# Cross-attention, layer norms and a two-expert-per-token mixture of experts

A Trainium2 kernel in raw Bass, and a series of changes to it. Each change is traced through the code, then its result is given.

`stage_order` builds one list of steps, and the sync, tensor, scalar, vector and gpsimd programs each walk that list and run the steps named in their own `stages`. Attention works on 64 batches in 16 chunks, and router steps then scatter token rows into per-expert areas of `xs` through `SW`. The expert phase runs 39 blocks of 512 rows: `BX`, `BW1` and `BW2` load, `BT` prepares a block, `M1` and `M2` are the two layers, and `YC`, `YT` and `SA` turn, weight and scatter the result into `ys`. The closing `YL` and `YA` steps load the two result rows of each token, add the residual and store the output. Semaphore counts order the engines; `pace` ties the gpsimd scatters to the count of finished `M1` steps at their place in the list.

## The inputs

The reference program's inputs, by name, type and shape:

~~~text
x: float32 [64, 128, 128]
ctx_768: float32 [64, 77, 96]
L0_xattn_q_w: float32 [128, 128]
L0_xattn_q_b: float32 [128]
L0_xattn_kv_w: float32 [96, 256]
L0_xattn_kv_b: float32 [256]
L0_xattn_proj_w: float32 [128, 128]
L0_xattn_proj_b: float32 [128]
L0_ffn_gamma: float32 [128]
L0_ffn_beta: float32 [128]
L0_ffn_router_w: float32 [8, 128]
L0_ffn_W1: float32 [8, 128, 512]
L0_ffn_W2: float32 [8, 512, 128]
~~~

## The kernel

This version passes the check below. Parts that the changes do not touch are left out, as marked.

~~~python
from contextlib import ExitStack
import concourse.bass as bass
from concourse import mybir
F = mybir.dt.float32
R = mybir.dt.float32r
U32 = mybir.dt.uint32
ALU = mybir.AluOpType
ACT = mybir.ActivationFunctionType
AX = mybir.AxisListType
NB, S, D = 64, 128, 128
CS, CD = 77, 96
H, HD = 16, 8
E, FF = 8, 512
BLK = 512
NBLK = (2 * NB * S + E * (BLK - 1)) // BLK
AREA = NB * S + BLK
K1 = 18
NYO = 8
ROW = 144
NC = NB // 4
TC = 4 * S
KC = 4 * CS
SCALE = float(HD) ** -0.5
EPS = 1e-5
TEMP = 1.5
N_LDW, N_LDV, N_CV = 6 * 16, 13 * 16, 15
SLOTS = "SC0 Pv2 ST0 ON SC1 Pv3 ST1 MT SC2 ST2 PR Pu0 OT SC3 ST3 Pu1"
class Sems:
    def __init__(self, nc, ctx):
        self.nc, self.ctx, self.made = nc, ctx, {}
    def __getitem__(self, name):
        if name not in self.made:
            self.made[name] = self.ctx.enter_context(self.nc.semaphore("s_" + name))
        return self.made[name]
class Waiter:
    def __init__(self, eng, sems):
        self.eng, self.sems, self.met = eng, sems, {}
    def wait_ge(self, name, value):
        if value > self.met.get(name, 0):
            self.met[name] = value
            self.eng.wait_ge(self.sems[name], value)
def stage_order():
    at = lambda c, *names: [(n, c) for n in names] if 0 <= c < NC else []
    gap = lambda n: [None] * n
    def front(c0, i):
        c, n = c0 + 1, c0 + 2
        if i == 0:
            return at(c, "CT", "CH", "CL", "XT", "XP")
        if i == 1:
            return at(c, "KP", "QP", "KH") + at(n, "LX") + at(c, "KL", "QH", "QL") + [None]
        if i == 2:
            two = [("KG", c, 0), ("KG", c, 1), ("KG", c, 2), ("KG", c, 3), ("QG", c, 0), ("QG", c, 1)]
            return (two if 0 <= c < NC else []) + at(n, "A0", "A1", "A2") + (at(n, "WP") if n == 0 else [])
        two = [("QG", c, 2), ("QG", c, 3)]
        return (two if 0 <= c < NC else []) + at(c, "VP") + at(n, "XH")
    def norms(c):
        return (at(c, "B0", "B1", "B2") + gap(5) + at(c, "B3") + gap(9) + at(c, "C0", "C1", "C2") + gap(5) + at(c, "C3")
                + at(c, "XR") + gap(12) + at(c, "XS", "ZT") + gap(4) + at(c, "ZH", "ZL"))
    def router(c):
        return (at(c, "RT") + gap(6) + at(c, "LT") + gap(1) + at(c, "LS") + gap(2) + at(c, "LE") + gap(3)
                + [("TP", c, k) for k in range(13)] + gap(1) + at(c, "RK") + gap(2) + [("TP", c, k) for k in range(13, 17)])
    def rows(c):
        out = []
        for j in range(8):
            out += [("SW", c, j)] + gap(5 if c < NC - 4 else 2)
        return out
    def table(k):
        return ([("TA", k, j) for j in range(13)] + gap(3) + [("TM", k), ("TE", k)] + [("TA", k, j) for j in range(13, 18) if k == 1])
    def counted(c):
        i = COUNTED.index(c)
        return ([("PD",)] if c == NC - 1 else []) + [("TN", i, j) for j in range(3)] + {NC - 4: table(1), NC - 1: table(2)}.get(c, [])
    tails = [[], [], [], []]
    out, blocks = [], False
    scatters = []
    def put(step):
        if step:
            out.append(step)
            if step[:1] == ("TP",) and step[2] == 16:
                if blocks:
                    scatters.extend(("SW", step[1], j) for j in range(8))
                else:
                    tails[2] += gap(3) + rows(step[1])
            if step[:1] == ("TP",) and step[2] == 13 and step[1] in COUNTED:
                tails[3] += counted(step[1])
    def go():
        for steps in tails:
            put(steps.pop(0) if steps else None)
    ok = lambda b: 0 <= b < NB
    for t in range(-8, NB + 4):
        c0, i = divmod(t, 4)
        if i == 1 and 0 <= c0 - 2 < NC:
            tails[0] += norms(c0 - 2)
        if i == 1 and 0 <= c0 - 3 < NC:
            tails[1] += router(c0 - 3)
        if t >= 4 and t % 6 == 4 and t // 6 < E:
            put(("WL", t // 6))
        if t >= 5 and t % 6 in (5, 0) and (t - 5) // 6 < E:
            put(("WS", (t - 5) // 6, 0 if t % 6 == 5 else 1))
        near = front(c0, i)
        steps = []
        if t % 2 == 1 and ok(t + 1):
            put(("KD", (t + 1) // 2))
        if t % 2 == 0 and ok(t):
            steps.append(("QD", t // 2))
        of = {"SC": ("SC", t), "ST": ("ST", t - 2), "Pv": ("PV", t - 3), "Pu": ("PV", t - 2), "ON": ("ON", t - 4),
              "MT": ("MT", t - 1), "PR": ("PR", t - 4), "OT": ("OT", t - 3)}
        for s in SLOTS.split():
            name, b = of[s[:2]]
            if ok(b):
                steps.append((name, b, int(s[2:])) if s[2:] else (name, b))
        n = max(len(steps), 1)
        fed = 0
        for k in range(n):
            if k < len(steps):
                put(steps[k])
            while near and fed < len(near) * (k + 1) // n:
                put(near[fed])
                fed += 1
            go()
        for step in near[fed:]:
            put(step)
    tails[1] += gap(max(len(tails[0]) - len(tails[1]), 0) + 3) + router(NC - 2)
    tails[0] += norms(NC - 1)
    tails[1] += gap(max(len(tails[0]) - len(tails[1]), 0) + 5) + router(NC - 1)
    blocks = True
    scatters += [step for step in tails[2] if step]
    tails[2] = []
    results = []
    for step in expert_steps():
        put(step)
        if step[0] in ("M1", "M2"):
            go()
            go()
        if step[0] == "YT":
            results += [("SA", step[1], q) for q in range(4)]
        if step[0] == "M1":
            late = step[1] >= 10 and step[2] == 3
            for _ in range(2 if late else 1):
                if scatters:
                    put(scatters.pop(0))
                elif results and step[1] >= 2 + results[0][1]:
                    put(results.pop(0))
        if step[0] == "YT" and step[1] == NBLK - 1:
            for step in results:
                put(step)
    return out
COUNTED = (7, 11, 12, 15)
BANKED = ("XT", "QP", "CT", "KP", "QG", "KG", "VP", "MT", "OT", "ON", "PR", "ZT", "RT", "LT", "RK", "TM")
def bank_uses(order):
    uses, taken, n, late = {}, [0, 0, 0], 0, False
    for step in order:
        late = late or step[0] == "BT"
        if step[0] in BANKED:
            k = 2 if late else n % 3
            uses[step] = (k, taken[k])
            taken[k] += 1
            n += 1
    return uses, taken
LAG = 3
FIRST_SUM = 29
def expert_steps():
    out = [("BX", 0), ("BW1", 0), ("BW2", 0), ("BX", 1), ("BW1", 1), ("BW2", 1), ("BX", 2), ("BW1", 2), ("BW2", 2), ("BT", 0)]
    rest = list(range(NC))
    loaded = added = 0
    for k in range(4 * NBLK + LAG + 4):
        u, f = divmod(k, 4)
        if u < NBLK:
            out.append(("M1", u, f))
            if f == 3 and u + 3 < NBLK:
                out.append(("BW1", u + 3))
        if f == 0 and 0 <= u - 2 < NBLK:
            out.append(("YT", u - 2))
        if f == 1 and u + 1 < NBLK:
            out.append(("BT", u + 1))
        k2 = k - LAG
        if 0 <= k2 < 4 * NBLK:
            u2, f2 = divmod(k2, 4)
            out.append(("M2", u2, f2))
            if f2 == 3:
                out.append(("YC", u2))
                if u2 + 3 < NBLK:
                    out.append(("BW2", u2 + 3))
        if f == 1 and u >= 2 and rest:
            out.append(("RL", rest.pop(0)))
        if f == 2 and u + 3 < NBLK:
            out.append(("BX", u + 3))
        if f == 0 and FIRST_SUM <= u < NBLK:
            if loaded > added:
                out.append(("YA", added))
                added += 1
            out.append(("YL", loaded))
            loaded += 1
    for c in range(loaded, NC):
        out.append(("YL", c))
        out.append(("YA", c - 1))
    return out + [("YA", NC - 1)]
def xattn_moe(nc, x, ctx_in, qw, qb, kw, kb, vw, vb, pw, pb, gam, bet, rwT, W1, W2, ident, sel, one24, iota, cst, tok, spare, out):
    st = ExitStack()
    with st:
        sems = Sems(nc, st)
        def tile(ctx, name, shape, dt=F, n=1):
            ts = [ctx.enter_context(nc.sbuf_tensor(f"{name}_{i}" if n > 1 else name, shape, dt)) for i in range(n)]
            return ts[0] if n == 1 else ts
        xs = nc.dram_tensor("xs", (E * AREA + (E - 1) * BLK, ROW), F, kind="Internal").ap()
        wsd = nc.dram_tensor("wsd", (E, 4, 128, 512), F, kind="Internal").ap()
        ys = nc.dram_tensor("ys", (2 * NB * S + (2 * E - 1) * BLK, D), F, kind="Internal").ap()
        res = nc.dram_tensor("res", (NB, S, D), F, kind="Internal").ap()
        xn = tile(st, "xn", [128, TC], F, 2)
        tri = tile(st, "tri", [128, 128])
        ones = tile(st, "ones", [128, 128])
        tri24 = tile(st, "tri24", [128, 24, 24])
# ... lines 212 to 264 left out
        left = tile(st, "left", [128, 2, 16])
        tab = tile(st, "tab", [128, NBLK, 10])
        padi = tile(st, "padi", [128, 8], U32)
        offi = tile(st, "offi", [128, NBLK], U32)
# ... lines 269 to 291 left out
        P = tile(sa, "P", [CS, 4 * S], F, 4)
# ... lines 293 to 318 left out
        pt = lambda name, n: [st.enter_context(nc.psum_tensor(f"{name}{i}", [128, 512], F)) for i in range(n)]
# ... lines 320 to 334 left out
        def bank(*step):
            s, n = uses[step]
            return pm[s], f"pm{s}", n
        def freed(*step):
            s, n = uses[step]
            return f"pm{s}", n + 1
# ... lines 341 to 344 left out
        def _(eng):
            w = Waiter(eng, sems)
            def load(dst, src, name):
                eng.dma_start(dst, src).then_inc(sems[name], 16)
            def x_load(c):
                load(xin[c % 4][:, :, :], x[4 * c:4 * c + 4].rearrange("b n d -> n b d"), f"lx{c % 4}")
            def c_load(c):
                load(cin[c % 3][:, :, :], ctx_in[4 * c:4 * c + 4].rearrange("b m d -> m b d"), f"lc{c % 3}")
            def LX(c):
                if c >= 4:
                    w.wait_ge(*freed("PR", 4 * (c - 4) + 3))
# ... lines 356 to 361 left out
            def sel_load(g):
                w.wait_ge("c_sel", g - 1)
                load(stg[g % 2][:, :, :], sel[:, 4 * g - 8:4 * g - 4, :], f"ld_sel{g % 2}")
            def XT(c):
                if c == 0:
                    sel_load(2)
                    sel_load(3)
            def KD(p):
                c, i, s = p // 2, 2 * (p % 2), p % 2
                for g in range(4):
# ... lines 372 to 375 left out
                for j in range(4):
                    load(kd[s][32 * j:32 * j + 32, :, :, j, :].rearrange("p i g m -> p (i g) m").bitcast(F),
                         kc[c % 2][32 * j:32 * j + 32, i:i + 2, :, :].rearrange("p i g m -> p (i g) m").bitcast(F), f"kd{s}")
            def QD(p):
                c, i, s = p // 2, 2 * (p % 2), p % 2
                for g in range(4):
# ... lines 382 to 385 left out
                for j in range(4):
                    load(qd[s][32 * j:32 * j + 32, :, :, j, :].rearrange("p i g m -> p (i g) m").bitcast(F),
                         qc[c % 2][32 * j:32 * j + 32, i:i + 2, :, :].rearrange("p i g m -> p (i g) m").bitcast(F), f"qd{s}")
            def MT(b):
                p = b // 2
                w.wait_ge(*freed("MT", b))
                w.wait_ge(f"qd{p % 2}", 64 * (p // 2 + 1))
                load(qd[p % 2][24:25, b % 2, :, :, :].rearrange("p g j n -> p (g j) n").bitcast(F), nm[b % 2][:, :].bitcast(F),
                     f"nm{b % 2}")
            def XS(c):
                w.wait_ge("xr", 4 * c + 4)
                load(res[4 * c:4 * c + 4].rearrange("b n d -> n b d"), xr[c % 2][:, :, :], f"sx{c % 2}")
            def WL(e_):
                s = e_ % 2
                w.wait_ge("wlo", 2 * (e_ - 1))
                load(wr[s][:, 0, :], W1[e_], f"wr{s}")
                load(wr[s][:, 1, :].rearrange("p (k d) -> p k d", k=4), W2v[e_], f"wr{s}")
            def WS(e_, k):
                if k:
                    w.wait_ge("wlo", 2 * e_ + 2)
                    load(wsd[e_].rearrange("a p w -> p a w"), ws[:, :, :].bitcast(F), "wst")
            def many(src, lo, hi, top):
                return list(nc.values_load_multi_w_load_instructions(src[0:1, lo:hi], engines=[mybir.EngineType.SP], min_val=0,
                                                                     max_val=top)[1])
            def PD():
                w.wait_ge("padi", 1)
                for at in many(padi, 0, E, E * AREA - BLK):
                    load(xs[bass.ds(at, BLK), :].rearrange("(p q) w -> p (q w)", p=128),
                         spare[0:BLK, :].rearrange("(p q) w -> p (q w)", p=128), "pads")
            at_row, at_exp = {}, {}
            def BX(u):
                if u not in at_row:
                    w.wait_ge("tab", 1 if u < K1 else 2)
                    top = min(u + 4, K1 if u < K1 else NBLK)
                    at_row.update(zip(range(u, top), many(offi, u, top, E * AREA + (E - 2) * BLK)))
                    at_exp.update(zip(range(u, top), many(ebi, u, top, E - 1)))
                    for s in range(2):
                        w.wait_ge(f"sw{s}", 128 * ((NC - 2 - s) // 2 if u < K1 else NC // 2))
                    if u >= K1:
                        w.wait_ge("pads", 16 * (E + 1))
                if u == 1:
# ... lines 427 to 429 left out
                load(flat(xb[u % 3]), xs[bass.ds(at_row[u], BLK), :].rearrange("(p q) w -> p (q w)", p=128), f"xb{u % 3}")
            def BW1(u):
                w.wait_ge("wst", 16 * E)
                w.wait_ge("wlo", 2 * E)
                w.wait_ge("M1", 4 * (u - 2))
                if u == 1:
                    w.wait_ge(*freed("PR", NB - 1))
                load(w1[u % 3].bitcast(F), wsd[bass.ds(at_exp[u], 1), 0:2].rearrange("e a p w -> p (e a) w"), f"w1{u % 3}")
            def BW2(u):
                w.wait_ge("M2", 4 * (u - 2))
                load(w2[u % 3].bitcast(F), wsd[bass.ds(at_exp[u], 1), 2:4].rearrange("e a p w -> p (e a) w"), f"w2{u % 3}")
            def RL(c):
                w.wait_ge(*freed("PR", NB - 1))
                w.wait_ge(f"sx{c % 2}", 16 * (c // 2 + 1))
                load(rr[:, c, :], lines(rows_res, c), "rr")
            def YL(c):
                k = c % 4
                w.wait_ge(f"so{k}", 16 * (c // 4))
                last = K1 + 7 if c < 8 else K1 + 12 if c < 12 else NBLK - 1
                for s in range(NYO):
                    w.wait_ge(f"ys{s}", 64 * ((last - s) // NYO + 1))
                load(y0[k][:, :], lines(ys[0:NB * S], c), f"cb{k}")
                load(y1[k][:, :], lines(ys[NB * S:2 * NB * S], c), f"cb{k}")
            x_load(0)
            load(idf[:, :], ident, "ld_id")
            c_load(0)
            for dst, src in ((wst[:, 0, :], qw), (wst[0:CD, 1, :], kw), (wst[:, 2, 0:8], rwT), (cols[:, 0:1], qb),
                             (cols[:, 1:2], kb), (cols[:, 4:5], one24)):
                load(dst, src, "ld_w")
            for g in range(2):
                load(stg[g][:, :, :], sel[:, 8 + 4 * g:12 + 4 * g, :], f"ld_sel{g}")
            for dst, src in ((vwf[:, :], vw), (pwf[:, :], pw), (vbb[:, :], vb), (pbb[:, :], pb), (cols[:, 2:3], gam),
                             (cols[:, 3:4], bet), (iot[:, :, :], iota), (tri[:, :], cst[:, 0:128]),
                             (flat(tri24), cst[:, 128:704]), (places[:, :], cst[:, 704:713]),
                             (eo2[:, :], cst[:, 713:738]), (pair[0][:, 1, :], cst[:, 738:754]), (pair[1][:, 1, :], cst[:, 738:763])):
                load(dst, src, "ld_v")
            load(tokf[0][:, :], tok, "ld_t")
            load(xs[E * AREA:, :].rearrange("(p q) w -> p (q w)", q=4), spare[BLK:, :].rearrange("(p q) w -> p (q w)", q=4), "pads")
            w.wait_ge("ld_t", 16)
            stages = {"LX": LX, "XT": XT, "KD": KD, "QD": QD, "MT": MT, "XS": XS, "WL": WL, "WS": WS, "PD": PD, "BX": BX, "BW1": BW1, "BW2": BW2, "RL": RL, "YL": YL}
            for name, *at in order:
                if name in stages:
                    stages[name](*at)
            for k in range(4):
                w.wait_ge(f"so{k}", 16 * (NC // 4))
        @block.tensor
        def _(eng):
            w = Waiter(eng, sems)
            def three(dst, wh, wl, xh_, xl, name):
                eng.matmul(dst, wl, xh_, start=True, stop=False)
                eng.matmul(dst, wh, xh_, start=False, stop=False)
                eng.matmul(dst, wh, xl, start=False, stop=True).then_inc(sems[name], 1)
            def XT(c):
                w.wait_ge("ld_id", 16)
                w.wait_ge("xh", 4 * c + 4)
                t, s, n = bank("XT", c)
                w.wait_ge(s, n)
                for i in range(4):
                    ins = eng.transpose(t[:, i * 128:(i + 1) * 128], xh[c % 2][:, i, :], idf[:, :])
                ins.then_inc(sems["xT"], 1)
            def QP(c):
                w.wait_ge("c_lo", 3)
                w.wait_ge(*freed("XT", c))
                t, s, n = bank("QP", c)
                w.wait_ge(s, n)
                three(t[:, :], qwh[:, :], qwl[:, :], xTh[:, :], xTl[:, :], "q")
# ... lines 496 to 503 left out
            def KP(c):
                w.wait_ge("cl", c + 1)
                t, s, n = bank("KP", c)
                w.wait_ge(s, n)
                three(t[:, 0:KC], kwh[:, :], kwl[:, :], ch[:, :], cl[:, :], "k")
# ... lines 509 to 531 left out
            def SC(b, g):
                c, i, p, k = b // 4, b % 4, b // 2, 4 * b + g
                w.wait_ge(*qc_done(c, g))
                w.wait_ge(f"kd{p % 2}", 64 * (p // 2 + 1))
                w.wait_ge("mx", k - 1)
                eng.matmul(ps[k % 2][:, 0:KC], qc[c % 2][:, i, g, :], kd[p % 2][:, b % 2, g, :, :], start=True,
                           stop=True).then_inc(sems["S"], 1)
            def MT(b):
                w.wait_ge("mx", 4 * b + 4)
                t, s, n = bank("MT", b)
                w.wait_ge(s, n)
                eng.transpose(t[0:16, 0:128], mx[b % 2][:, :], idf[:, :]).then_inc(sems["mT"], 1)
            def ST(b, g):
                c, i, p, k = b // 4, b % 4, b // 2, 4 * b + g
                w.wait_ge(f"nm{b % 2}", 16 * (b // 2 + 1))
                w.wait_ge("p", k - 1)
                eng.matmul(pT[k % 2][0:CS, :], kc[c % 2][:, i, g, :], qd[p % 2][:, b % 2, g, :, :], start=True,
                           stop=True).then_inc(sems["T"], 1)
# ... lines 550 to 567 left out
            def ON(b):
                w.wait_ge(*freed("OT", b))
                t, s, n = bank("ON", b)
                w.wait_ge(s, n)
                eng.transpose(t[:, 0:128], on[b % 2][:, :], idf[:, :]).then_inc(sems["onT"], 1)
            def PR(b):
                w.wait_ge(*freed("ON", b))
                t, s, n = bank("PR", b)
                w.wait_ge(s, n)
                eng.matmul(t[:, 0:128], oT[b % 2][:, :], pwf[:, :], start=True, stop=True).then_inc(sems["pr"], 1)
            def ZT(c):
# ... lines 579 to 583 left out
                ins.then_inc(sems["zT"], 1)
            def RT(c):
                w.wait_ge("zl", c + 1)
                t, s, n = bank("RT", c)
                w.wait_ge(s, n)
                three(t[:, :], rwh[:, :], rwl[:, :], zh[:, :], zl[:, :], "rt")
            def LT(c):
                w.wait_ge(*freed("RT", c))
                t, s, n = bank("LT", c)
                w.wait_ge(s, n)
# ... lines 594 to 608 left out
            def TM(k):
                w.wait_ge("ta", 13 if k == 1 else 31)
                t, s, n = bank("TM", k)
                w.wait_ge(s, n)
                m = 10 * (K1 if k == 1 else NBLK - K1)
                eng.matmul(t[:, 0:m], ones[:, :], flat(diag)[:, 0:m], start=True, stop=True).then_inc(sems["tm"], 1)
            def BT(u):
                w.wait_ge(f"xb{u % 3}", 16 * (u // 3 + 1))
                w.wait_ge("pm1", before[1])
                w.wait_ge("xnb", u)
                w.wait_ge("yo", min(u - 2, K1))
                for q in range(4):
                    ins = eng.transpose(pm[1][:, q * 128:(q + 1) * 128], xb[u % 3][:, q, 0:128], idf[:, :])
                ins.then_inc(sems["bT"], 1)
            def M1(u, f):
                k = 4 * u + f
                w.wait_ge(f"w1{u % 3}", 16 * (u // 3 + 1))
# ... lines 626 to 629 left out
            def M2(u, f):
# ... lines 631 to 642 left out
                eng.matmul(t[:, :], w2[u % 3][:, 0, fs], sl[k % 6][:, :], start=False, stop=(f == 3)).then_inc(sems["M2"], 1)
            def YT(u):
                w.wait_ge("yT", u + 1)
                if u < K1:
# ... lines 647 to 661 left out
        def _(eng):
            w = Waiter(eng, sems)
            def sel_copy(g):
                w.wait_ge(f"ld_sel{g % 2}", 16 * (g // 2 + 1))
                eng.copy(selr[:, (4 * g + 8) % 16:(4 * g + 8) % 16 + 4, :], stg[g % 2][:, :, :]).then_inc(sems["c_sel"], 1)
            def XT(c):
                t, s, _ = bank("XT", c)
                w.wait_ge("xT", c + 1)
# ... lines 670 to 674 left out
            def QP(c):
                t, s, _ = bank("QP", c)
                w.wait_ge("c_qb", 1)
                w.wait_ge("q", c + 1)
                w.wait_ge("ql", c)
                eng.activation(qf[:, :], t[:, :], ACT.Identity, bias=cols[:, 0:1], scale=SCALE).then_inc(sems[s], 1)
            def CT(c):
                t, s, _ = bank("CT", c)
                w.wait_ge("cT", c + 1)
                if c >= 2:
                    w.wait_ge("v", c - 1)
                eng.copy(cf[c % 2][:, :], t[0:CD, 0:KC]).then_inc(sems[s], 1)
# ... lines 687 to 704 left out
            def KG(c, g):
# ... lines 706 to 711 left out
                eng.activation(kc[c % 2][:, :, g, :], t[:, 0:KC].rearrange("p (i n) -> p i n", i=4), ACT.Identity,
                               bias=cols[:, 4:5]).then_inc(sems[s], 1)
            def MT(b):
                t, s, _ = bank("MT", b)
                w.wait_ge("mT", b + 1)
                if b >= 2:
                    w.wait_ge(f"nm{b % 2}", 16 * (b // 2))
                eng.copy(nm[b % 2][:, :], t[0:16, 0:128]).then_inc(sems[s], 1)
            def ST(b, g):
                k = 4 * b + g
                w.wait_ge("T", k + 1)
                w.wait_ge("Og", k - 3)
                eng.activation(P[k % 4][:, :], pT[k % 2][0:CS, :], ACT.Exp).then_inc(sems["p"], 1)
            def PV(b, g):
                if g < 3:
                    return
                w.wait_ge("Og", 4 * b + 4)
                w.wait_ge("oX", b - 1)
                w.wait_ge("c_v", N_CV)
                eng.copy(osb[b % 2][:, :, :], po[:, :]).then_inc(sems["osb"], 1)
            def ON(b):
                t, s, _ = bank("ON", b)
                w.wait_ge("onT", b + 1)
                w.wait_ge("pr", b - 1)
                eng.copy(oT[b % 2][:, :], t[:, 0:128]).then_inc(sems[s], 1)
            def ZT(c):
# ... lines 738 to 741 left out
                eng.activation(xn[c % 2][:, :], t[:, :], ACT.Identity, bias=cols[:, 3:4],
                               scale=cols[:, 2:3]).then_inc(sems[s], 1)
            def RT(c):
                t, s, _ = bank("RT", c)
                w.wait_ge("rt", c + 1)
                w.wait_ge("lT", c)
                eng.copy(lg[:, :], t[0:8, :]).then_inc(sems[s], 1)
            def LE(c):
                w.wait_ge(*freed("LT", c))
                eng.activation(sm[c % 2][:, 1, :, :], sm[c % 2][:, 0, :, :], ACT.Exp, scale=1.0 / TEMP).then_inc(sems["r2"], 1)
            def WS(e_, k):
                s = e_ % 2
                w.wait_ge(f"wr{s}", 32 * (e_ // 2 + 1))
                w.wait_ge("wst", 16 * e_)
                eng.copy(ws[:, 2 * k, :], wr[s][:, k, :]).then_inc(sems["whi"], 1)
            def BT(u):
                w.wait_ge(*freed("PR", NB - 1))
                w.wait_ge("bT", u + 1)
                w.wait_ge("gl", u - 1)
                eng.activation(xnb[u % 2][:, :], pm[1][:, :], ACT.Identity, bias=cols[:, 3:4], scale=cols[:, 2:3]).then_inc(sems["xnb"], 1)
            def M1(u, f):
                k = 4 * u + f
                t = hid[k % 4]
                w.wait_ge("M1", k + 1)
                w.wait_ge("sl", k - 2)
                eng.activation(sf[k % 3][:, :], t[:, :], ACT.Silu).then_inc(sems["sf"], 1)
                w.wait_ge("M2", k - 5)
                eng.activation(sh[k % 6][:, :], t[:, :], ACT.Silu).then_inc(sems["sh"], 1)
            def YC(u):
                if u < FIRST_SUM:
                    return
                w.wait_ge("yT", u)
                w.wait_ge("M2", 4 * u + 4)
                w.wait_ge("yX", u - 1)
                eng.copy(yT[u % 2][:, :], (pm[0], po)[u % 2][:, :]).then_inc(sems["yT"], 1)
            def YA(c):
                w.wait_ge("yr", c + 1)
                eng.dma_start(lines(rows_out, c), y0[c % 4][:, :]).then_inc(sems[f"so{c % 4}"], 16)
            stages = {"XT": XT, "QP": QP, "CT": CT, "KP": KP, "QG": QG, "KG": KG, "MT": MT, "ST": ST, "PV": PV, "ON": ON, "ZT": ZT,
                      "RT": RT, "LE": LE, "WS": WS, "BT": BT, "M1": M1, "YC": YC, "YA": YA}
            for name, *at in order:
                if name in stages:
                    stages[name](*at)
        @block.vector
        def _(eng):
            w = Waiter(eng, sems)
            def stats(c, k, src, *i4):
                if c >= 1:
                    w.wait_ge(f"mv{k}", 4 * c)
                for i in i4:
                    eng.bn_stats(bst[:, k, i, :], src[:, i, :]).then_inc(sems[f"bst{k}"], 1)
            def aggr(c, k):
                w.wait_ge(f"bst{k}", 4 * c + 4)
                if c >= 2:
                    w.wait_ge(f"rs{k}", c - 1)
# ... lines 797 to 799 left out
            def A0(c):
                w.wait_ge(f"lx{c % 4}", 16 * (c // 4 + 1))
                stats(c, 0, xin[c % 4], 0, 1)
            def A1(c):
                stats(c, 0, xin[c % 4], 2, 3)
            def A2(c):
                aggr(c, 0)
            def WP(c):
# ... lines 808 to 818 left out
                eng.tensor_tensor(rwl[:, 0:8], wst[:, 2, 0:8], rwh[:, 0:8].bitcast(F), ALU.subtract).then_inc(sems["c_lo"], 1)
            def XT(c):
                t, s, _ = bank("XT", c)
                w.wait_ge("xTh", c + 1)
                eng.tensor_tensor(xTl[:, :], t[:, :], xTh[:, :].bitcast(F), ALU.subtract).then_inc(sems[s], 1)
            def QH(c):
                w.wait_ge(*freed("QP", c))
                w.wait_ge("qc", 4 * c)
                eng.tensor_copy(qh[:, :], qf[:, :]).then_inc(sems["qh"], 1)
            def QL(c):
                w.wait_ge("qh", c + 1)
                eng.tensor_tensor(ql[:, :], qf[:, :], qh[:, :].bitcast(F), ALU.subtract).then_inc(sems["ql"], 1)
            def CH(c):
                w.wait_ge(*freed("CT", c))
                w.wait_ge("k", c)
                eng.tensor_copy(ch[:, :], cf[c % 2][:, :]).then_inc(sems["ch"], 1)
            def CL(c):
                w.wait_ge("ch", c + 1)
                eng.tensor_tensor(cl[:, :], cf[c % 2][:, :], ch[:, :].bitcast(F), ALU.subtract).then_inc(sems["cl"], 1)
            def KH(c):
                w.wait_ge(*freed("KP", c))
                w.wait_ge("kc", 4 * c)
                eng.tensor_copy(kh[:, :], kf[:, :]).then_inc(sems["kh"], 1)
            def KL(c):
                w.wait_ge("kh", c + 1)
                eng.tensor_tensor(kl[:, :], kf[:, :], kh[:, :].bitcast(F), ALU.subtract).then_inc(sems["kl"], 1)
            def QG(c, g):
                if g % 2:
                    return
                t, s, _ = bank("QG", c, g)
                w.wait_ge("qc", 4 * c + g + 1)
# ... lines 850 to 867 left out
            def SC(b, g):
                k = 4 * b + g
                w.wait_ge("S", k + 1)
                w.wait_ge("mT", b - 1)
                eng.tensor_reduce(mx[b % 2][:, 4 * g:4 * g + 4], ps[k % 2][:, 0:KC].rearrange("p (j m) -> p j m", j=4),
                                  AX.X, ALU.max, negate=True).then_inc(sems["mx"], 1)
# ... lines 874 to 892 left out
            def B0(c):
                for b in range(4 * c, 4 * c + 4):
                    w.wait_ge(*freed("PR", b))
                stats(c, 1, x1[c % 3], 0, 1)
            def B1(c):
                stats(c, 1, x1[c % 3], 2, 3)
            def B2(c):
                aggr(c, 1)
            def C0(c):
                w.wait_ge("hh", 4 * c + 4)
                stats(c, 2, hh[c % 2], 0, 1)
            def C1(c):
                stats(c, 2, hh[c % 2], 2, 3)
            def C2(c):
                aggr(c, 2)
            def ZH(c):
                w.wait_ge(*freed("ZT", c))
                w.wait_ge("rt", c)
                eng.tensor_copy(zh[:, :], xn[c % 2][:, :]).then_inc(sems["zh"], 1)
            def ZL(c):
                w.wait_ge("zh", c + 1)
                eng.tensor_tensor(zl[:, :], xn[c % 2][:, :], zh[:, :].bitcast(F), ALU.subtract).then_inc(sems["zl"], 1)
            after = dict(r1=1, r3=2, r4=3, r5=4, r6=8, r7=12, r8=13, oh=14, msk=15, msum=16, dst=17, tokf=18, psel=19, prow=20)
            def ready(c, name):
                if c >= 0:
                    w.wait_ge("router", 20 * c + after[name])
            def logits(c):
                return bank("LT", c)[0][:, 0:32].rearrange("p (i e) -> p i e", e=8)
            def LT(c):
                w.wait_ge("lT", c + 1)
                eng.tensor_reduce(s4[c % 2][:, 0, :], logits(c), AX.X, ALU.max).then_inc(sems["router"], 1)
            def LS(c):
                ready(c, "r1")
                eng.tensor_tensor(sm[c % 2][:, 0, :, :], logits(c), s4[c % 2][:, 0, :].unsqueeze(2).to_broadcast([128, 4, 8]),
                                  ALU.subtract).then_inc(sems[bank("LT", c)[1]], 1)
            def TP(c, k):
# ... lines 929 to 1000 left out
                else:
                    ready(c, "prow")
                    eng.tensor_copy(idx[b][:, :], prow[:, :]).then_inc(sems["idx"], 1)
            def WS(e_, k):
                s = e_ % 2
                w.wait_ge("whi", 2 * e_ + k + 1)
                eng.tensor_tensor(ws[:, 2 * k + 1, :], wr[s][:, k, :], ws[:, 2 * k, :].bitcast(F),
                                  ALU.subtract).then_inc(sems["wlo"], 1)
# ... lines 1009 to 1021 left out
            def TA(k, j):
# ... lines 1023 to 1065 left out
                elif j == 13:
                    step(eng.tensor_scalar(left[:, 0, :], upto[0][:, 0:16], -1.0, float(K1 * BLK), ALU.mult, ALU.add))
                elif j == 14:
                    step(eng.scalar_tensor_tensor(left[:, 1, :], left[:, 0, :], 0.0, segs[0][:, :], ALU.max, ALU.min))
# ... lines 1070 to 1075 left out
            def TE(k):
                t, s, _ = bank("TM", k)
                lo, hi = (0, K1) if k == 1 else (K1, NBLK)
                v = t[:, 0:10 * (hi - lo)].rearrange("p (u w) -> p u w", w=10)
                w.wait_ge("tm", k)
                eng.tensor_copy(offi[:, lo:hi], v[:, :, 0])
                eng.tensor_copy(ebi[:, lo:hi], v[:, :, 1]).then_inc(sems["tab"], 1)
                eng.tensor_copy(tab[:, lo:hi, :], v).then_inc(sems[s], 1)
            def BT(u):
                s = u % 2
                w.wait_ge(*freed("PR", NB - 1))
                w.wait_ge(f"xb{u % 3}", 16 * (u // 3 + 1))
                w.wait_ge(*freed("TM", 1 if u < K1 else 2))
                w.wait_ge("w4", u)
                eng.tensor_tensor(w8[:, :, :, :], xb[u % 3][:, :, 128:144].rearrange("p q (a e) -> p q a e", a=2),
                                  tab[:, u, 2:10].unsqueeze(1).unsqueeze(1).to_broadcast([128, 4, 2, 8]), ALU.mult).then_inc(sems["w8"], 1)
                w.wait_ge("xnb", u + 1)
                w.wait_ge("M1", 4 * (u - 1))
                eng.tensor_copy(gh[s][:, :], xnb[s][:, :]).then_inc(sems["gh"], 1)
                w.wait_ge("gh", u + 1)
# ... lines 1096 to 1102 left out
                eng.tensor_copy(to[u % (NYO + 4)][:, :], w4[u % (NYO + 4)][:, :, 1]).then_inc(sems["to"], 1)
            def M1(u, f):
                k = 4 * u + f
                w.wait_ge("sf", k + 1)
                w.wait_ge("sh", k + 1)
                w.wait_ge("M2", k - 5)
                eng.tensor_tensor(sl[k % 6][:, :], sf[k % 3][:, :], sh[k % 6][:, :].bitcast(F), ALU.subtract).then_inc(sems["sl"], 1)
            def YC(u):
                if u >= FIRST_SUM:
                    return
                s = u % 2
                w.wait_ge("M2", 4 * u + 4)
                w.wait_ge("yX", u - 1)
                eng.tensor_copy(yT[s][:, :], (pm[0], po)[s][:, :]).then_inc(sems["yT"], 1)
            def YT(u):
                s = u % 2
                w.wait_ge("yX", u + 1)
                w.wait_ge("w4", u + 1)
                if u >= NYO:
                    w.wait_ge(f"ys{u % NYO}", 64 * (u // NYO))
                eng.tensor_tensor(yo[u % NYO][:, :, :], pm[1 if u < K1 else 2][:, :].rearrange("p (q d) -> p q d", q=4),
                                  w4[u % (NYO + 4)][:, :, 0:1].to_broadcast([128, 4, 128]), ALU.mult).then_inc(sems["yo"], 1)
            def YA(c):
                k = c % 4
                w.wait_ge(f"cb{k}", 32 * (c // 4 + 1))
                eng.tensor_tensor(y1[k][:, :], y1[k][:, :], y0[k][:, :], ALU.add).then_inc(sems["ya"], 1)
                w.wait_ge("ya", c + 1)
                w.wait_ge("rr", 16 * NC)
                eng.tensor_tensor(y0[k][:, :], y1[k][:, :], rr[:, c, :], ALU.add).then_inc(sems["yr"], 1)
            eng.memset(po[:, :], 0.0).then_inc(sems["c_v"], 1)
            eng.memset(nhalf[:, :], -0.5).then_inc(sems["c_v"], 1)
            for i in range(2):
                eng.memset(v9[i][:, :, :], 1.0).then_inc(sems["c_v"], 1)
                eng.memset(osb[i][:, :, :], 0.0).then_inc(sems["c_v"], 1)
            eng.memset(ones[:, :], 1.0).then_inc(sems["c_v"], 1)
            eng.memset(msk[:, 0:2, :], 0.0).then_inc(sems["c_v"], 1)
            eng.memset(msum[:, 0:2, :], 0.0).then_inc(sems["c_v"], 1)
            eng.memset(mcum[:, 0, :], 0.0).then_inc(sems["c_v"], 1)
            for i in range(2):
                eng.memset(past[i][:, 0:1], 1.0).then_inc(sems["c_v"], 1)
                eng.memset(upto[i][:, 0:1], 0.0).then_inc(sems["c_v"], 1)
            eng.memset(past[1][:, 25:26], 0.0).then_inc(sems["c_v"], 1)
            eng.memset(span[0][:, 0:8], 0.0).then_inc(sems["c_v"], 1)
            w.wait_ge("ld_v", N_LDV)
            eng.tensor_scalar(tsum[0][:, :], eoff[:, :], 1.0 / 128, None, ALU.mult).then_inc(sems["tsum"], 1)
            stages = {"A0": A0, "A1": A1, "A2": A2, "WP": WP, "XT": XT, "QH": QH, "QL": QL, "CH": CH, "CL": CL, "KH": KH, "KL": KL,
                      "QG": QG, "VP": VP, "SC": SC, "OT": OT, "PR": PR, "B0": B0, "B1": B1, "B2": B2, "C0": C0, "C1": C1, "C2": C2,
                      "ZH": ZH, "ZL": ZL, "LT": LT, "LS": LS, "TP": TP, "WS": WS, "TN": TN, "TA": TA, "TE": TE, "BT": BT, "M1": M1,
                      "YC": YC, "YT": YT, "YA": YA}
            for name, *at in order:
                if name in stages:
                    stages[name](*at)
        @block.gpsimd
        def _(eng):
            w = Waiter(eng, sems)
            def clear(i):
                eng.memset(kd[i][:, :, :, :, :].bitcast(F), 0.0).then_inc(sems["c_kd"], 1)
                eng.memset(qd[i][:, :, :, :, :].bitcast(F), 0.0).then_inc(sems["c_qd"], 1)
            def moments(c, k):
                b = c % 2
                w.wait_ge("c_v", N_CV)
                w.wait_ge(f"mv{k}", 4 * c + 4)
                eng.tensor_scalar(ve[b][:, k, :], mv[b][:, k, :, 1], EPS, None, ALU.add).then_inc(sems[f"ve{k}"], 1)
                eng.tensor_scalar(ng[b][:, k, :], mv[b][:, k, :, 0], -1.0, None, ALU.mult).then_inc(sems[f"nm_{k}"], 1)
                w.wait_ge(f"ve{k}", c + 1)
                eng.tensor_tensor(rs[b][:, k, :], ve[b][:, k, :], nhalf[:, :], ALU.pow).then_inc(sems[f"rs{k}"], 1)
            def apply(c, k, dst, src, name):
                b = c % 2
                w.wait_ge(f"rs{k}", c + 1)
                for i in range(4):
                    eng.tensor_scalar(dst[:, i, :], src[:, i, :], ng[b][:, k, i:i + 1], rs[b][:, k, i:i + 1], ALU.add,
                                      ALU.mult).then_inc(sems[name], 1)
            def A2(c):
                moments(c, 0)
            def XH(c):
                w.wait_ge("xT", c - 1)
                apply(c, 0, xh[c % 2], xin[c % 4], "xh")
                if c == 0:
                    clear(1)
            def XP(c):
                w.wait_ge("ld_v", N_LDV)
                w.wait_ge("xh", 4 * c + 4)
                for i in range(4):
                    eng.tensor_tensor(xin[c % 4][:, i, :], xin[c % 4][:, i, :], pbb[:, :], ALU.add).then_inc(sems["xp"], 1)
            def B2(c):
                moments(c, 1)
            def B3(c):
                w.wait_ge("c_lo", 3)
                if c >= 2:
                    w.wait_ge("xr", 4 * (c - 1))
                    w.wait_ge("bst2", 4 * (c - 1))
                apply(c, 1, hh[c % 2], x1[c % 3], "hh")
            def C2(c):
                moments(c, 2)
            def C3(c):
                w.wait_ge("zT", c - 1)
                if c >= 2:
                    w.wait_ge(f"sw{c % 2}", 128 * (c // 2))
                apply(c, 2, zz[c % 2][:, :, 0:128], hh[c % 2], "zz")
# ... lines 1202 to 1208 left out
            def pace(*step):
                w.wait_ge("S", scored[step])
                w.wait_ge("M1", layered[step])
            def SW(c, j):
                b = c % 2
                pace("SW", c, j)
                w.wait_ge("idx", c + 1)
                w.wait_ge("wd", 2 * c + 2)
# ... lines 1217 to 1240 left out
def _constants():
# ... lines 1242 to 1246 left out
    rows = np.concatenate([tri24[0], [0.0], off, off, off, off, [E * AREA], np.tile(np.arange(E), 3), [E - 1]]).astype(np.float32)
# ... lines 1248 to 1250 left out
def _tokens():
    import numpy as np
    own = np.arange(128).reshape(128, 1) + S * np.arange(4).reshape(1, 4)
    return own.astype(np.float32)
# ... lines 1255 to 1262 left out
def kernel(**inputs):
# ... lines 1264 to 1283 left out
    for name, a in args:
        a = np.ascontiguousarray(a)
        arrays[f"in_{name}"] = a
        aps.append(nc.dram_tensor(f"in_{name}", a.shape, mybir.dt.from_np(a.dtype), kind="ExternalInput").ap())
    o = nc.dram_tensor("out_0", (NB, S, D), F, kind="ExternalOutput").ap()
# ... lines 1289 to 1292 left out
~~~

## The check

Each version is built for the chip and then run in the instruction-level simulator with its race detector on. The run must end, and the outputs must be finite and agree with the reference within bounds. A version can fail by a data race (a PSUM bank conflict among them), a semaphore race, a deadlock, NaN or inf, wrong values, a read of memory that it has not written, or a refusal by the build. The simulator fills memory that was never written with NaN and refuses most reads of bytes that still belong to an earlier tile.

## Change 1, to the kernel above

~~~diff
--- before.py
+++ after.py
@@ -134,7 +134,7 @@
         if step[0] == "YT":
             results += [("SA", step[1], q) for q in range(4)]
         if step[0] == "M1":
-            late = step[1] >= 10 and step[2] == 3
+            late = len(results) > 4 and step[1] >= K1 and step[2] == 3
             for _ in range(2 if late else 1):
                 if scatters:
                     put(scatters.pop(0))
@@ -157,7 +157,7 @@
             n += 1
     return uses, taken
 LAG = 3
-FIRST_SUM = 29
+FIRST_SUM = 28
 def expert_steps():
     out = [("BX", 0), ("BW1", 0), ("BW2", 0), ("BX", 1), ("BW1", 1), ("BW2", 1), ("BX", 2), ("BW1", 2), ("BW2", 2), ("BT", 0)]
     rest = list(range(NC))
@@ -184,7 +184,7 @@
             out.append(("RL", rest.pop(0)))
         if f == 2 and u + 3 < NBLK:
             out.append(("BX", u + 3))
-        if f == 0 and FIRST_SUM <= u < NBLK:
+        if f == 3 and FIRST_SUM <= u < NBLK:
             if loaded > added:
                 out.append(("YA", added))
                 added += 1
~~~

The change makes the second scatter slot after an `M1` step depend on more than four queued results and on `K1`, starts the final sums one block earlier, and moves them to `f == 3`. Two things are to be checked: whether each `SA` precedes what `YT`'s `ys` wait needs through `yo` reuse, and whether `YL`'s `ys` waits depend only on scatters that can finish without later sync loads.

`YT(u)` on vector waits `w.wait_ge(f"ys{u % NYO}", 64 * (u // NYO))`, so from block 8 it needs the four `SA` of block u − 8, which is 4u − 28 scatters. Of the 40 `M1` slots in blocks 0 to 9, 6 find nothing, 24 take `SW` steps and 10 take `SA`. Blocks 10 to 17 place four each, and later blocks five while more than four are queued. `YT(u)` stands behind `M1(u+2, 0)`, where 4u − 21 are placed up to u = 16 and 5u − 37 or enough after. Each such wait looks back in `order`.

`YL(0)` has `last` = 25 and stands behind `M1(28, 3)`. Before block 30, 42 + 60 = 102 `SA` are placed, so `SA(25, 2)` and `SA(25, 3)` need `M1` counts 121 and 122. Block 30's `BX` and `BW1` and block 29's `BW2` were issued in block 27, ahead of `YL(0)`. Vector's `BT(30)` (block 29, `f == 1`) precedes `YA(0)` (block 29, `f == 3`), and scalar has drained `hid` through `M1(29, 3)`. Both scatters can finish. `YL(1)` to `YL(7)` ask for the same blocks, `YL(8)`, in block 36, needs `SA(30, 3)`, placed in block 34, and the loads with `last` = 38 follow `YT(38)`, which puts the remaining results.

Verdict: it passes the check.

Result: the version passed the check.

## Change 2, on top of change 1

~~~diff
--- before.py
+++ after.py
@@ -186,14 +186,14 @@
             out.append(("BX", u + 3))
         if f == 3 and FIRST_SUM <= u < NBLK:
             if loaded > added:
-                out.append(("YA", added))
+                out.append(("CA", added))
                 added += 1
-            out.append(("YL", loaded))
+            out.append(("CL", loaded))
             loaded += 1
     for c in range(loaded, NC):
-        out.append(("YL", c))
-        out.append(("YA", c - 1))
-    return out + [("YA", NC - 1)]
+        out.append(("CL", c))
+        out.append(("CA", c - 1))
+    return out + [("CA", NC - 1)]
 def xattn_moe(nc, x, ctx_in, qw, qb, kw, kb, vw, vb, pw, pb, gam, bet, rwT, W1, W2, ident, sel, one24, iota, cst, tok, spare, out):
     st = ExitStack()
     with st:
@@ -442,7 +442,7 @@
                 w.wait_ge(*freed("PR", NB - 1))
                 w.wait_ge(f"sx{c % 2}", 16 * (c // 2 + 1))
                 load(rr[:, c, :], lines(rows_res, c), "rr")
-            def YL(c):
+            def CL(c):
                 k = c % 4
                 w.wait_ge(f"so{k}", 16 * (c // 4))
                 last = K1 + 7 if c < 8 else K1 + 12 if c < 12 else NBLK - 1
@@ -466,7 +466,7 @@
             load(tokf[0][:, :], tok, "ld_t")
             load(xs[E * AREA:, :].rearrange("(p q) w -> p (q w)", q=4), spare[BLK:, :].rearrange("(p q) w -> p (q w)", q=4), "pads")
             w.wait_ge("ld_t", 16)
-            stages = {"LX": LX, "XT": XT, "KD": KD, "QD": QD, "MT": MT, "XS": XS, "WL": WL, "WS": WS, "PD": PD, "BX": BX, "BW1": BW1, "BW2": BW2, "RL": RL, "YL": YL}
+            stages = {"LX": LX, "XT": XT, "KD": KD, "QD": QD, "MT": MT, "XS": XS, "WL": WL, "WS": WS, "PD": PD, "BX": BX, "BW1": BW1, "BW2": BW2, "RL": RL, "CL": CL}
             for name, *at in order:
                 if name in stages:
                     stages[name](*at)
@@ -774,11 +774,11 @@
                 w.wait_ge("M2", 4 * u + 4)
                 w.wait_ge("yX", u - 1)
                 eng.copy(yT[u % 2][:, :], (pm[0], po)[u % 2][:, :]).then_inc(sems["yT"], 1)
-            def YA(c):
+            def CA(c):
                 w.wait_ge("yr", c + 1)
                 eng.dma_start(lines(rows_out, c), y0[c % 4][:, :]).then_inc(sems[f"so{c % 4}"], 16)
             stages = {"XT": XT, "QP": QP, "CT": CT, "KP": KP, "QG": QG, "KG": KG, "MT": MT, "ST": ST, "PV": PV, "ON": ON, "ZT": ZT,
-                      "RT": RT, "LE": LE, "WS": WS, "BT": BT, "M1": M1, "YC": YC, "YA": YA}
+                      "RT": RT, "LE": LE, "WS": WS, "BT": BT, "M1": M1, "YC": YC, "CA": CA}
             for name, *at in order:
                 if name in stages:
                     stages[name](*at)
@@ -1122,7 +1122,7 @@
                     w.wait_ge(f"ys{u % NYO}", 64 * (u // NYO))
                 eng.tensor_tensor(yo[u % NYO][:, :, :], pm[1 if u < K1 else 2][:, :].rearrange("p (q d) -> p q d", q=4),
                                   w4[u % (NYO + 4)][:, :, 0:1].to_broadcast([128, 4, 128]), ALU.mult).then_inc(sems["yo"], 1)
-            def YA(c):
+            def CA(c):
                 k = c % 4
                 w.wait_ge(f"cb{k}", 32 * (c // 4 + 1))
                 eng.tensor_tensor(y1[k][:, :], y1[k][:, :], y0[k][:, :], ALU.add).then_inc(sems["ya"], 1)
@@ -1148,7 +1148,7 @@
             stages = {"A0": A0, "A1": A1, "A2": A2, "WP": WP, "XT": XT, "QH": QH, "QL": QL, "CH": CH, "CL": CL, "KH": KH, "KL": KL,
                       "QG": QG, "VP": VP, "SC": SC, "OT": OT, "PR": PR, "B0": B0, "B1": B1, "B2": B2, "C0": C0, "C1": C1, "C2": C2,
                       "ZH": ZH, "ZL": ZL, "LT": LT, "LS": LS, "TP": TP, "WS": WS, "TN": TN, "TA": TA, "TE": TE, "BT": BT, "M1": M1,
-                      "YC": YC, "YT": YT, "YA": YA}
+                      "YC": YC, "YT": YT, "CA": CA}
             for name, *at in order:
                 if name in stages:
                     stages[name](*at)
~~~

The change renames the final load and sum steps `YL` and `YA` to `CL` and `CA` in the step list and the sync, scalar and vector programs. Two things are to be checked: whether every former `YA` handler, vector and scalar, is reached under `CA`, and whether each `CL` entry in `order` selects only its intended function in the sync and vector `stages`.

`("CA", c)` is emitted where `("YA", c)` was, and both the scalar and the vector `stages` now hold `"CA": CA`. No other step carries that name, so the sum and the output store keep their handlers.

`CL` is already a step: `front` emits `at(c, "CT", "CH", "CL", "XT", "XP")`, and vector's own `CL` subtracts `ch`. The sync table now also answers it. At t = -4 sync meets `("CL", 0)` ahead of `XT(0)`, skips the `so0` wait of 0, takes `last` = 25 and waits for `ys0` at 64 × 4 = 256. Only `SA` scatters raise `ys0`; they need blocks loaded by `BX`, which is behind this wait on the same queue.

Everything sync still owes is lost. `sel_load(2)` never runs, so scalar's `sel_copy(2)` lacks `ld_sel0` at 32, and vector's `QH(0)` never sees the second `pm0` count, which `QP(0)` gives after `CT(0)`. Gpsimd's `moments(1, 0)` waits for `mv0` at 8 from chunk 1. The closing `CL` entries would also rerun vector's context subtraction, but they lie far behind the stall.

Verdict: it deadlocks.

Result: the version deadlocked.

~~~text
DeadlockException: Deadlock detected!
simulate(): machine quiescent with 30 timeline(s) still parked — deadlock:
  core 0 I-11173: parked on SemWait { wait: SyncWait { sync_type: semaphore, id: 123, ant_name: Some("s_pm0"), wait_mode: sem_ge_imm, wait_value: Some(2), wait_reg: None }, receive_overhead_ns: 7 }
  core 0 I-11175: parked on DeviceAcquire { device: Engine { engine: DVE, component: WAIT_STAGE }, role: OTHER, parts: DeviceParts { mask: 65535, mode: 0 } }
  core 0 I-11177: parked on DeviceAcquire { device: Engine { engine: DVE, component: WAIT_STAGE }, role: OTHER, parts: DeviceParts { mask: 65535, mode: 0 } }
  core 0 I-11179: parked on DeviceAcquire { device: Engine { engine: DVE, component: WAIT_STAGE }, role: OTHER, parts: DeviceParts { mask: 65535, mode: 0 } }
[cut]
~~~

## Change 3, on top of change 1

~~~diff
--- before.py
+++ after.py
@@ -184,7 +184,7 @@
             out.append(("RL", rest.pop(0)))
         if f == 2 and u + 3 < NBLK:
             out.append(("BX", u + 3))
-        if f == 3 and FIRST_SUM <= u < NBLK:
+        if f == 0 and FIRST_SUM <= u < NBLK:
             if loaded > added:
                 out.append(("YA", added))
                 added += 1
~~~

The change moves the final sums' `YA` and `YL` steps from `f == 3` back to `f == 0`, still starting at block 28. Two things are to be checked: whether the `SA` steps behind `YL`'s `ys` waits are paced only by `M1` steps not held up by `YL` or `YA`, and whether `y0` and `y1` slots are stored through `so` before reloading.

`YL(0)` now follows `M1(28, 0)` and, with `last` = 25, needs `ys1` at 64 × 4 = 256: all `SA` of blocks 1, 9, 17 and 25. Ten `SA` are placed before block 10, four per block up to 17, and five per block from 18, so 10 + 32 + 60 = 102 precede block 30. `SA(25, 2)` therefore takes the slot behind `M1(30, 0)`, and `pace` holds it for an `M1` count of 121.

`M1(30, 0)` needs block 30's operand, which vector's `BT(30)` writes at `f == 1` of block 29. `YA(0)` sits at `f == 0` of block 29, earlier on the vector queue, and waits for `cb0` at 32. Both increments come from the two loads that end `YL(0)`. So sync waits at `ys1` = 224 for gpsimd, gpsimd at 120 `M1` for tensor, tensor for vector's `BT(30)`, and vector for sync. The circle is closed.

The slots are no help. `YL(4)` waits for `so0` at 16, the store of `YA(0)`, which protects `y0[0]` and `y1[0]` but comes after the stall.

Verdict: it deadlocks.

Result: the version deadlocked.

~~~text
DeadlockException: Deadlock detected!
simulate(): machine quiescent with 6 timeline(s) still parked — deadlock:
  Core 0: SP waits for PL, PL waits for PE, PE waits for DVE, DVE waits for SP.
  Core 0: SP is stuck at I-2164 (EventSemaphore, just before kernel.py:348): s_ys1 (Sem155) is 224 and must be >= 256. PL I-17156 (DMACopy, kernel.py:1225) would add 16, but comes 1 instruction after I-17155, where PL is stuck; 5 more instructions would add to it.
  Core 0: PL is stuck at I-17155 (RegisterMove, just before kernel.py:1225): s_M1 (Sem150) is 120 and must be >= 121. PE I-7969 (Matmult, kernel.py:481) would add 1, but comes 3 instructions after I-7966, where PE is stuck; 35 more instructions would add to it.
[cut]
~~~

## Change 4, to the kernel above

~~~diff
--- before.py
+++ after.py
@@ -157,18 +157,19 @@
             n += 1
     return uses, taken
 LAG = 3
+SHARED = 10
 FIRST_SUM = 29
 def expert_steps():
     out = [("BX", 0), ("BW1", 0), ("BW2", 0), ("BX", 1), ("BW1", 1), ("BW2", 1), ("BX", 2), ("BW1", 2), ("BW2", 2), ("BT", 0)]
     rest = list(range(NC))
-    loaded = added = 0
+    loaded = 0
     for k in range(4 * NBLK + LAG + 4):
         u, f = divmod(k, 4)
         if u < NBLK:
             out.append(("M1", u, f))
             if f == 3 and u + 3 < NBLK:
                 out.append(("BW1", u + 3))
-        if f == 0 and 0 <= u - 2 < NBLK:
+        if f == (3 if u < NBLK - 6 else 0) and 0 <= u - 2 < NBLK:
             out.append(("YT", u - 2))
         if f == 1 and u + 1 < NBLK:
             out.append(("BT", u + 1))
@@ -185,15 +186,19 @@
         if f == 2 and u + 3 < NBLK:
             out.append(("BX", u + 3))
         if f == 0 and FIRST_SUM <= u < NBLK:
-            if loaded > added:
-                out.append(("YA", added))
-                added += 1
+            if loaded > 1:
+                out.append(("YS", loaded - 2))
+            if loaded > 0:
+                out.append(("YA", loaded - 1))
             out.append(("YL", loaded))
             loaded += 1
-    for c in range(loaded, NC):
-        out.append(("YL", c))
-        out.append(("YA", c - 1))
-    return out + [("YA", NC - 1)]
+    for c in range(loaded, NC + 2):
+        if c < NC:
+            out.append(("YL", c))
+        if c <= NC:
+            out.append(("YA", c - 1))
+        out.append(("YS", c - 2))
+    return out
 def xattn_moe(nc, x, ctx_in, qw, qb, kw, kb, vw, vb, pw, pb, gam, bet, rwT, W1, W2, ident, sel, one24, iota, cst, tok, spare, out):
     st = ExitStack()
     with st:
~~~

The change moves most `YT` steps from `f == 0` to `f == 3`, rewrites how the closing `YA` and `YL` steps are listed, and adds `YS` steps and a constant `SHARED`. Two things are to be checked: whether the `stages` tables issue each output store exactly once given `YA` and `YS`, and whether every `yo` count that tensor's `BT` awaits comes from `YT` steps earlier in `order`.

`YS` is in none of the printed `stages` dictionaries and the diff adds it to none, so `if name in stages` drops it, and `SHARED` is read nowhere. `YA(0)` to `YA(8)` are emitted in blocks 30 to 38, and the closing loop gives `YA(9)` to `YA(15)`. Each output store is issued exactly once.

Tensor's `BT(u)` waits `w.wait_ge("yo", min(u - 2, K1))`. For blocks 1 and 2 the value is not positive and `Waiter` skips it; `BT(3)` asks for 1, which vector's `YT(0)` gives. `BT(3)` is emitted at `f == 1` of block 2. `YT(0)` is now emitted at `f == 3` of block 2, behind it on every queue.

Tensor stands in `BT(3)` with `yo` at 0, so its own `YT(0)` transposes are not issued and `yX` stays 0. Vector also reaches `BT(3)` before `YT(0)` and waits there for `xnb` at 4. Scalar's `BT(3)` would raise it, but waits for `bT` at 4, which is the increment on tensor's stalled transposes. Tensor waits for vector, vector for scalar, scalar for tensor.

Verdict: it deadlocks.

Result: the version deadlocked.

~~~text
DeadlockException: Deadlock detected!
simulate(): machine quiescent with 22 timeline(s) still parked — deadlock:
  Core 0: PE waits for DVE, DVE waits for ACT, ACT waits for PE.
  Core 0: PE is stuck at I-6624 (Matmult, kernel.py:626): s_yo (Sem204) is 0 and must be >= 1. DVE I-14156 
~~~

## Change 5, on top of change 1

~~~diff
--- before.py
+++ after.py
@@ -134,7 +134,7 @@
         if step[0] == "YT":
             results += [("SA", step[1], q) for q in range(4)]
         if step[0] == "M1":
-            late = len(results) > 4 and step[1] >= K1 and step[2] == 3
+            late = step[1] >= 10 and step[2] == 3
             for _ in range(2 if late else 1):
                 if scatters:
                     put(scatters.pop(0))
~~~

The change restores the earlier rule that gives a second scatter slot after the last `M1` of every block from block 10 on, keeping sums from block 28 at `f == 3`. Two things are to be checked: whether every `SA` stays after the `YT` whose `yo` it sends, and whether `YL`'s `ys` waits can be met without loads queued behind it.

`results` grows only under `if step[0] == "YT":`, after that step has been put. Ten `SA` are placed before block 10, and each later block offers five slots, so 10 + 5(u − 10) are placed before block u. At `M1(32, 0)` that is 120, equal to the 4 × 30 queued by `YT(0)` to `YT(29)`. The list is empty, the slot stays unused, and `YT(30)` follows. Its four scatters take the slots of `M1(32, 1)`, `M1(32, 2)` and the two of `M1(32, 3)`, and that pattern repeats. No `SA` comes before its `YT`.

`YL(0)` has `last` = 25. Before block 28, 100 `SA` are placed, so `SA(25, 0)` to `SA(25, 3)` follow `M1(28, 0)` to `M1(28, 3)`, needing an `M1` count of at most 116. `YL(0)` is emitted later in that same last position. Block 28's `BX` and `BW1` were issued in block 25. `YL(8)`, in block 36, has `last` = 30, and `SA(30, 3)` sits in block 32. The loads with `last` = 38 come after `YT(38)` has flushed the list. Every target lies ahead of its wait in `order`.

Verdict: it passes the check.

Result: the version passed the check.

## Change 6, on top of change 5

~~~diff
--- before.py
+++ after.py
@@ -157,7 +157,7 @@
             n += 1
     return uses, taken
 LAG = 3
-FIRST_SUM = 28
+FIRST_SUM = 29
 def expert_steps():
     out = [("BX", 0), ("BW1", 0), ("BW2", 0), ("BX", 1), ("BW1", 1), ("BW2", 1), ("BX", 2), ("BW1", 2), ("BW2", 2), ("BT", 0)]
     rest = list(range(NC))
~~~

The change raises `FIRST_SUM` from 28 to 29, so the final sums, still at `f == 3`, and the move of `YC` to the scalar engine both begin one block later. Two things are to be checked: whether the `yT` and `yX` waits order the handover of `YC` at block 29, and whether `YL`'s `ys` targets are reachable from its new places in `order`.

Vector's `YC` returns for `u >= FIRST_SUM` and scalar's for `u < FIRST_SUM`, so each block has one writer. Vector raises `yT` to 29 with blocks 0 to 28; the Trainium skill ("PSUM — Partial Sum Buffer") states that the VectorE queue is strict FIFO. Scalar's `YC(29)` waits for `yT` at 29, `M2` at 120 and `yX` at 28. The last means that `YT(27)`, the previous reader of `yT[1]`, is finished. Tensor's `YT(29)` waits for `yT` at 30, which only scalar's copy gives. The handover is ordered.

`YL(0)` now stands behind `M1(29, 3)`. With five slots per block from block 10, 100 `SA` precede block 28, and `SA(25, 3)`, the last that `last` = 25 needs, follows `M1(28, 3)`. `YL(8)` is in block 37 and needs `SA(30, 3)` from block 32. `YL(10)` onward follow the whole loop, where `YT(38)` has put the remaining results. `YL(4)`, in block 33, waits for the store of `YA(0)`, emitted in block 30. All targets are raised by steps earlier in `order`.

Verdict: it passes the check.

Result: the version passed the check.
